# A change to a kernel

A Trainium2 kernel in Tile for eight cores. Each change is traced through the code before it is run; then its result is given, and at the end why.

## The inputs

From the reference program:

~~~python
kernel_name = 'mk_adaln_d1_jaxref_r4_824275'
~~~

The reference program's inputs, by name, type and shape, before any split over the cores:

~~~text
L0_attn_x: bfloat16 [8, 512, 256]
L0_attn_W_attn: bfloat16 [256, 768]
L0_attn_b_attn: bfloat16 [768]
L0_attn_W_proj: bfloat16 [256, 256]
L0_attn_b_proj: bfloat16 [256]
L0_attn_bias_table: bfloat16 [32, 16]
L0_ffn_Wg: bfloat16 [8, 256]
L0_ffn_W1: bfloat16 [8, 512, 256]
L0_ffn_b1: bfloat16 [8, 512]
L0_ffn_A1: bfloat16 [8, 16, 256]
L0_ffn_B1: bfloat16 [8, 512, 16]
L0_ffn_W2: bfloat16 [8, 256, 512]
L0_ffn_b2: bfloat16 [8, 256]
L0_ffn_A2: bfloat16 [8, 16, 512]
L0_ffn_B2: bfloat16 [8, 256, 16]
L0_ffn_W3: bfloat16 [8, 512, 256]
L0_ffn_b3: bfloat16 [8, 512]
L0_ffn_A3: bfloat16 [8, 16, 256]
L0_ffn_B3: bfloat16 [8, 512, 16]
L0_c: bfloat16 [8, 256]
L0_wmod: bfloat16 [256, 1536]
~~~

## The kernel

This version passes the check below. Parts that the changes do not touch are left out, as marked.

~~~python
import math
import numpy as np
import concourse.bass as bass
from concourse import mybir
from concourse.kernels.custom_comms.operand import DstId, remote_transfer
from concourse.libnrt import PhysicalAddress, get_dma_mask_from_physical, logical_to_physical_core_id
_AX = ("core_a", "core_b", "hbm")
F32 = mybir.dt.float32
FR = mybir.dt.float32r
BF = mybir.dt.bfloat16
U32 = mybir.dt.uint32
I32 = mybir.dt.int32
F16 = mybir.dt.float16
AF = mybir.ActivationFunctionType
ALU = mybir.AluOpType
T = 512
NE = 8
GROUPS = [list(range(8))]
def input_shard_spec():
    s = {"L0_attn_x": (_AX, None, None), "L0_c": (_AX, None)}
    for n in ("W1", "A1", "B1", "W2", "A2", "B2", "W3", "A3", "B3"):
        s["L0_ffn_" + n] = (_AX, None, None)
    return s
def _bucket_diff():
    d = np.arange(384) - 127
    rp = np.maximum(d, 0)
    big = 16 + (np.log(np.maximum(rp, 1).astype(np.float32) / 16) / math.log(8) * 16).astype(np.int32)
    b = np.where(rp < 16, rp, np.minimum(big, 31))
    m = np.zeros((32, 384), np.float32)
    m[b, np.arange(384)] = 1.0
    m[31] -= 1.0
    return m
def kernel(tc, ins, outs):
    nc = tc.nc
    V, S, G, PE, SP = nc.vector, nc.scalar, nc.gpsimd, nc.tensor, nc.sync
    I = {k.replace("L0_", ""): v for k, v in ins.items()}
# ... lines 37 to 40 left out
    for p in range(128):
        cst_np[p, 128 + (p // 16) % 2] = 0.25
        cst_np[p, 132 + p // 32] = 1.0 if p % 32 == 16 else 0.0
    cst_np[:, 136:144] = np.arange(8)
    for p in range(128):
# ... lines 46 to 51 left out
    vec_d = nc.dram_tensor("vecbias", [16, 384], F32)
    raw_d = nc.dram_tensor("rawbias", [16, 384], F32)
    ET = mybir.EngineType
# ... lines 55 to 57 left out
    ):
        ps_pool = tc.psum_pool(name="ps", bufs=1)
        PS = ps_pool.__enter__()
        def ps_s():
            return PS.tile([128, 2, 512], F32, name="s", tag="s", bufs=3)
        def ps_sb():
            return PS.tile([128, 2048], BF, name="sb", tag="s", bufs=3)
        def ps_y():
            return PS.tile([128, 512], F32, name="y", tag="y", bufs=2)
        def ps_yb():
            return PS.tile([128, 1024], BF, name="yb", tag="y", bufs=2)
        ps_m = ps_y
        cache = {}
        def ct(shape, dt, name):
            if name not in cache:
                cache[name] = C.tile(shape, dt, name=name)
            return cache[name]
        att_pool = tc.sbuf_pool(name="att", bufs=1)
        A = att_pool.__enter__()
        def at(shape, dt, name):
            return A.tile(shape, dt, name=name)
        S.preload_act_table_set("natural_log_exp_and_others")
        c_sb = ct([128, 2], BF, "c_sb")
        S.dma_start(out=c_sb[:], in_=I["c"][0].rearrange("(k p) -> p k", p=128))
# ... lines 82 to 91 left out
        S.dma_start(out=lb[:, 0:4, :], in_=I["ffn_B1"][0].rearrange("(hb p) r -> p hb r", p=128))
        S.dma_start(out=lb[:, 4:8, :], in_=I["ffn_B3"][0].rearrange("(hb p) r -> p hb r", p=128))
        S.dma_start(out=lb[:, 8:10, :], in_=I["ffn_B2"][0].rearrange("(db p) r -> p db r", p=128))
        w1 = A.tile([128, 4, 256], BF, name="w1", tag="w1")
# ... lines 96 to 105 left out
        w3 = A.tile([128, 4, 256], BF, name="w3", tag="w3")
# ... lines 107 to 114 left out
        def vcols(i0, ni, c0, nc_):
            return bass.AP(tensor=vbase.tensor, offset=vbase.offset + 2048 * i0 + c0,
                           ap=[list(vbase.ap[0]), [1024, 2 * ni], [288, 4], [128, 2], [1, nc_]])
        G.memset(vp[:].bitcast(F32), 0.0)
# ... lines 119 to 135 left out
        def layernorm_stats(src, name, adds=True):
            st = ct([128, 4, 6], F32, name + "st")
            mv = ct([128, 4, 2], F32, name + "mv")
            rs = ct([128, 4], F32, name + "rs")
            for tb in range(4):
                V.bn_stats(out=st[:, tb, :], in_=src[:, tb, :])
            for tb in range(4):
                V.bn_aggr(out=mv[:, tb, :], in_=st[:, tb, :])
            V.tensor_scalar(rs[:], mv[:, :, 1], 1e-5, None, ALU.add)
            S.activation(rs[:], rs[:], AF.Ln)
            S.activation(rs[:], rs[:], AF.Exp, scale=-0.5)
            return mv, rs
        def warm(n, wps=None):
            if wps is None:
                wps = ps_s()[:, 0, :]
            for _ in range(n):
                PE.matmul(wps.rearrange("p (a b) -> p a b", a=4), wz[:], wz[:].unsqueeze(1).broadcast_to((128, 4, 128)),
                          start=True, stop=True)
# ... lines 154 to 161 left out
        sg = ct([128, 2], F32, "sg")
        S.activation(sg[:], c_sb[:], AF.Exp, scale=-1.0)
        S.activation(bex[:], bps[0:16, 0:384], AF.Exp)
        mv1, rs1 = layernorm_stats(x_sb, "l1")
        V.tensor_scalar(sg[:], sg[:], 1.0, None, ALU.add)
        V.reciprocal(sg[:], sg[:])
        sl = ct([128, 2], F32, "sl")
# ... lines 169 to 185 left out
        S.dma_start(out=vec_d[:, :], in_=bex[:])
        E = at([128, 16, 256], F32, "E")
# ... lines 188 to 197 left out
        xn = A.tile([128, 4, 256], FR, name="xn", tag="xn")
        for tb in range(4):
# ... lines 200 to 205 left out
        def mod_cols(a0, blks):
            mps = ps_m()
            for a, blk in enumerate(blks):
                for m in range(2):
                    o = 2 * (2 * (a0 + a) + m)
                    for k in range(2):
                        PE.matmul(mps[:, o:o + 2], wm[:, k, blk * 256 + m * 128: blk * 256 + m * 128 + 128],
                                  shl[:, k, :], start=(k == 0), stop=(k == 1))
            V.tensor_copy(mcs[:, 4 * a0:4 * a0 + 8], mps[:, 4 * a0:4 * a0 + 8])
            mc2 = mcs[:].rearrange("p (a t) -> p a t", t=2)[:, 2 * a0:2 * a0 + 4, :]
            V.tensor_tensor(mcol[:, 2 * a0:2 * a0 + 4], mc2[:, :, 0], mc2[:, :, 1], ALU.add)
            V.tensor_scalar(mcol[:, 2 * a0 + 2:2 * a0 + 4], mcol[:, 2 * a0 + 2:2 * a0 + 4], 1.0, None, ALU.add)
        sa = lambda k: mcol[:, k:k + 1]
        ca = lambda k: mcol[:, 2 + k:3 + k]
        sb_ = lambda k: mcol[:, 4 + k:5 + k]
        cb = lambda k: mcol[:, 6 + k:7 + k]
        lbT = at([16, 1280], BF, "lbT")
        mine = at([128, 3072], BF, "mine")
        def lora_t(i0, i1):
            btp = ps_sb()
            for i in range(i0, i1):
                PE.transpose(btp[0:16, 128 * i:128 * i + 128], lb[:, i, :], idb[:])
            S.copy(lbT[:, 0:512], btp[0:16, 0:512])
            S.copy(lbT[:, 512:1280], btp[0:16, 512:1280])
        def prep13(wi, w):
            p = ps_s()
            for k in range(2):
                for hb in range(4):
                    PE.matmul(p[:, k, 128 * hb:128 * hb + 128], w[:, hb, 128 * k:128 * k + 128], idb[:],
                              start=(hb == 0), stop=False, skip_group_check=True)
                PE.matmul(p[:, k, :], la[:, 256 * wi + 128 * k:256 * wi + 128 * k + 128], lbT[:, 512 * wi:512 * wi + 512],
                          start=False, stop=True, skip_group_check=True)
            return lambda eng: eng(mine[:, wi * 1024:wi * 1024 + 1024], p[:].rearrange("p k f -> p (k f)"))
        def prep2(hh):
            p = ps_y()
            for h2 in range(2):
                hb = 2 * hh + h2
                for db in range(2):
                    PE.matmul(p[:, 256 * h2 + 128 * db:256 * h2 + 128 * db + 128],
                              w2[:, db, 128 * hb:128 * hb + 128],
                              idb[:], start=(h2 == 0 and db == 0), stop=False, skip_group_check=True)
                PE.matmul(p[:, 256 * h2:256 * h2 + 256], la[:, 512 + 128 * hb:512 + 128 * hb + 128],
                          lbT[:, 1024:1280], start=False, stop=(h2 == 1), skip_group_check=True)
            V.tensor_copy(mine[:, 2048 + 512 * hh:2048 + 512 * hh + 512], p[:])
        bvc = at([128, 2, 128], BF, "bvc")
        bpv = at([128, 256], F32, "bpv")
        def gate_row(a):
# ... lines 253 to 261 left out
            gsg = W.tile([128, T], F32, name="gsg", tag="ysb")[:, 0:256]
            gmn = W.tile([128, T], F32, name="gmn", tag="ysb")[:, 0:256]
# ... lines 264 to 266 left out
            V.scalar_tensor_tensor(gsg, g, 0.0, gsg, ALU.is_ge, ALU.mult)
            V.tensor_tensor(g, gmn, gsg, ALU.add)
        warm(2)
        lora_t(0, 10)
# ... lines 271 to 284 left out
        hT = A.tile([128, 2, T], FR, name="hT", tag="hT")
        hTr = ct([128, 2, T], FR, "hTr")
        rev = lambda ap: ap.rearrange("p (i c) -> p i c", i=4)[:, :, ::-1]
        for k in range(2):
            V.tensor_scalar(hT[:, k, :], hps[k][:], ca(k), sa(k), ALU.mult, ALU.add)
            S.activation(hTr[:, 1 - k, :].rearrange("p (i c) -> p i c", i=4), rev(hps[1 - k][:]), AF.Identity,
                         scale=ca(1 - k), bias=sa(1 - k))
        V.tensor_copy(bvc[:], bqk[:, 4:6].unsqueeze(2).broadcast_to((128, 2, 128)))
        bq1 = ct([128, 2], F32, "bq1")
# ... lines 294 to 298 left out
        def k_proj(b):
            pk = ps_y()
            for k in (1, 0):
                PE.matmul(pk[:], wa_r[:, k, 256 + 128 * b:256 + 128 * b + 128], hTr[:, k, :], start=(k == 1), stop=(k == 0))
            S.activation(kT[b][:], pk[:], AF.Identity, bias=bqk[:, 2 + b:3 + b])
        def q_proj(b):
            pq = ps_y()
            for k in range(2):
                PE.matmul(pq[:], wa_r[:, k, 128 * b:128 * b + 128], hT[:, k, :], start=(k == 0), stop=(k == 1))
            V.tensor_scalar(qm[0][b][:], pq[:], bqk[:, b:b + 1], msk[:, 0:1], ALU.add, ALU.mult)
            S.activation(qm[1][b][:], pq[:], AF.Identity, scale=msk[:, 1:2], bias=bq1[:, b:b + 1])
        k_proj(0)
        q_proj(0)
        for a in range(2):
            pv = ps_s()
            for c in range(2):
                for k in range(2):
                    PE.matmul(pv[:, 0, 256 * c:256 * c + 256], hTr[:, k, 128 * (2 * a + c):128 * (2 * a + c) + 128],
                              wa_r[:, k, 512:768], start=(k == 0), stop=(k == 1))
            (V.tensor_copy if a else S.copy)(vcols(2 * a, 2, 0, 16),
                                             pv[:, 0, :].rearrange("q (cb j p d) -> q cb j p d", j=4, p=2, d=16))
        mod_cols(2, (3, 4))
        every = ct([128, 8, 3072], BF, "every")
# ... lines 322 to 329 left out
        def gb_cols():
# ... lines 331 to 337 left out
            V.tensor_copy(t4[:], gps[:, 0:4])
            V.tensor_tensor(t[0][:], t4[:, 0:4:2], t4[:, 1:4:2], ALU.add)
            V.tensor_scalar(t[1][:], t[0][:], -0.25, None, ALU.min)
            V.scalar_tensor_tensor(t[2][:], t[0][:], 0.25, t[1][:], ALU.max, ALU.subtract)
            V.scalar_tensor_tensor(t[3][:], t[0][:], 0.0, t[2][:], ALU.is_ge, ALU.mult)
            V.tensor_tensor(gbc[:], t[1][:], t[3][:], ALU.add)
            V.tensor_tensor(b2c[:], b2c[:], gbc[:].unsqueeze(2).broadcast_to((128, 2, 8)), ALU.mult)
        def send_weights():
            with tc.collective(replica_groups=GROUPS, shared_outs=[every[:]], sems=1) as cc:
                (recv,) = cc.sems
                inc = cc.remote_dma_broadcast_einops(every[:], mine[:], remote_sem=recv, repeat="R p f -> S p R f")
                cc.wait_inc(recv, inc, acquire=[every[:]])
        V.tensor_copy(bvc[:], bqk[:, 4:6].unsqueeze(2).broadcast_to((128, 2, 128)))
        def v_bias():
            p = ps_y()
            for b in range(2):
                PE.matmul(p[:, 0:256], bvc[:, b, :], wpn[:, b, :], start=(b == 0), stop=(b == 1))
            V.tensor_tensor(bpv[:], p[:, 0:256], bpb[:], ALU.add)
        def gate_fold():
            G.tensor_tensor(wp_r[:], wp[:], ga.unsqueeze(1).broadcast_to((128, 4, 256)), ALU.mult)
        def small_t():
            b13p = ps_yb()
            PE.transpose(b13p[:, 0:64], b13[:], idb[0:64, 0:64])
            for k in range(2):
                PE.transpose(b13p[:, 64 + 8 * k:72 + 8 * k], wg[:, 128 * k:128 * k + 128], idb[0:8, 0:8])
                PE.transpose(b13p[:, 80 + 8 * k:88 + 8 * k], b2[:, 128 * k:128 * k + 128], idb[0:8, 0:8])
            V.tensor_copy(b13c[:], b13p[:, 0:64])
            V.tensor_copy(wgT[:], b13p[:, 64:80].rearrange("p (k e) -> p k e", k=2))
            V.tensor_copy(b2c[:], b13p[:, 80:96].rearrange("p (k e) -> p k e", k=2))
# ... lines 367 to 370 left out
        def router_w():
            for k in range(2):
                G.tensor_scalar(wgx[:, k, 0:8], wgT[:, k, :].bitcast(F32), cb(k), None, ALU.mult)
                G.tensor_scalar(wgx[:, k, 8:16], wgT[:, k, :].bitcast(F32), sb_(k), None, ALU.mult)
        def router_rows(scp):
            for k in range(2):
                PE.matmul(scp[:, 0:16], onr[:], wgx[:, k, :], start=(k == 0), stop=(k == 1))
            V.tensor_copy(sc[:], scp[:, 0:16])
        yn2 = [A.tile([128, 2, T], FR, name=f"yn{a}", tag=t) for a, t in enumerate(("xn", "hT"))]
        yn = [yn2[Q // 2][:, Q % 2, :] for Q in range(4)]
        rr = ct([128, 256], F32, "rr")
        def gate_resid():
            G.tensor_tensor(rr[:], bpv[:], ga, ALU.mult)
            V.scalar_tensor_tensor(wp_r[0:32, 0, :], rr[0:32, :], msk[0:32, 4:5], wp_r[0:32, 0, :].bitcast(F32),
                                   ALU.mult, ALU.add)
        small_t()
        pairs = []
# ... lines 388 to 393 left out
        NP = len(pairs)
        yps, pts, seen = {}, {}, {}
        def qk_exp(n):
            b, p, kind = pairs[n]
            sps = [ps_s() for _ in range(2)]
            def qk(g, par, i, o, w):
                PE.matmul(sps[g // 2][:, g % 2, o:o + w], kT[b][32 * g:32 * g + 32, 128 * i:128 * i + 128],
                          qm[par][b][32 * g:32 * g + 32, 128 * i:512], start=True, stop=True)
            for (i, o, w) in {0: [(0, 0, 512)], 1: [(3, 384, 128), (1, 0, 384)], 2: [(2, 0, 256), (2, 256, 256)]}[kind]:
                for g in range(4):
                    qk(g, o // 256 if kind == 2 else p, i, o, w)
            for u in range(2):
                pt = W.tile([128, 2, 512], FR, name="pt", tag="pt", bufs=5)
                pts[n, u] = pt
                S.activation(pt[:], sps[u][:], AF.Exp)
                if n == 0:
                    (k_proj if u == 0 else q_proj)(1)
        def pv_unit(n, u):
            b, p, kind = pairs[n]
            pt = pts.pop((n, u))
            for par in ((0, 1) if p is None else (p,)):
                if (b, par) not in yps:
                    yps[b, par] = ps_y()
            if kind == 0:
                todo = [(p, 0, 0, 512)]
            elif kind == 1:
                todo = [(p, 1, 0, 384), (p, 3, 384, 128)]
            else:
                todo = [(0, 2, 0, 256), (1, 2, 256, 256)]
            for (par, i, o, w) in todo:
# ... lines 424 to 429 left out
        def mults(n, u):
# ... lines 431 to 434 left out
            if kind == 2:
                Eq = E[:, h0:h0 + 4, :].rearrange("p (a h) c -> p a (h c)", a=2)
                G.tensor_tensor(pt[:, 1, :], ptf[:, 1, :], Eq[:, 1, :], ALU.mult)
                V.tensor_tensor(pt[:, 0, :], ptf[:, 0, :], Eq[:, 0, :], ALU.mult)
                return
            Eh = E[:, h0 + p:h0 + p + 3:2, :]
            if kind == 1:
                G.tensor_tensor(pt[:, :, 384:512], ptf[:, :, 384:512], Eh[:, :, 0:128], ALU.mult)
            V.tensor_tensor(pt[:, :, 0:256], ptf[:, :, 0:256], Eh, ALU.mult)
        class Post:
            def __init__(self, b, p):
                self.Q, self.y = 2 * b + p, yps[b, p]
            def copy(self):
                self.ysb = W.tile([128, T], FR, name="ysb", tag="ysb")
                V.tensor_copy(self.ysb[:], self.y[:])
            def rowsum(self):
                for tb in range(4):
                    PE.matmul(self.y[:, 4 * tb:4 * tb + 4], self.ysb[:, 128 * tb:128 * tb + 128], selL[:],
                              start=True, stop=True)
            def recip(self):
                rl = rla[:, self.Q, :]
                V.reciprocal(rl, self.y[:, 0:16])
                self.rb = W.tile([128, 16, 32], FR, name="rb", tag="rb")
                V.tensor_copy(self.rb[:], rl.unsqueeze(2).broadcast_to((128, 16, 32)))
            def spread(self):
                for tb in range(4):
                    PE.matmul(self.y[:, 128 * tb:128 * tb + 128],
                              self.rb[:, 4 * tb:4 * tb + 4, :].rearrange("p a b -> p (a b)"), idr[:],
                              start=True, stop=True)
            def scale(self):
                V.tensor_tensor(yn[self.Q], self.ysb[:].bitcast(F32), self.y[:], ALU.mult)
        fill = {0: [v_bias, gate_fold, lambda: prep2(0)], 1: [lambda: prep2(1)], 2: [send_weights],
                3: [gate_resid], 5: [gb_cols], 6: [router_w]}
        prev = None
        for n in range(NP):
# ... lines 470 to 474 left out
            if n >= 2:
                b, p, kind = pairs[n - 2]
                pv_unit(n - 2, 1)
                if kind == 2 or (kind == 1 and p == 1):
                    new = Post(b, 0 if kind == 2 else 1)
                    new.copy()
            mults(n, 0)
            if n >= 1:
                pv_unit(n - 1, 0)
            if prev:
                prev.spread()
                prev.scale()
            mults(n, 1)
            prev = new
            for f in fill.get(n, []):
                f()
        class Proj:
            def __init__(self, y, tok):
                self.y = y
                if tok:
# ... lines 495 to 497 left out
                    for tb in range(4):
                        PE.matmul(self.pj[tb], idb[:], x_sb[:, tb, :], start=(tb % 2 == 0), stop=False,
                                  skip_group_check=True)
                else:
                    self.xT = ps_s()[:, 0, :], ps_s()[:, 0, :]
                    for tb in range(4):
# ... lines 504 to 506 left out
            def tok(self, Q, tbs=range(4)):
                for tb in tbs:
                    PE.matmul(self.pj[tb], self.y[Q][:, 128 * tb:128 * tb + 128], wp_r[:, Q, :], start=False,
                              stop=(Q == 3 and tb % 2 == 1), skip_group_check=True)
            def feat(self, k):
                for Q in range(4):
                    PE.matmul(self.xT[k], wp_r[:, Q, 128 * k:128 * k + 128], self.y[Q], start=False,
                              stop=(Q == 3), skip_group_check=True)
# ... lines 515 to 519 left out
        prev.spread()
        prev.scale()
        y, y2 = yps[1, 1], ps_y()
        ysb = W.tile([128, T], FR, name="ysb", tag="ysb")
        rbl = W.tile([128, T], F32, name="rbl", tag="rb")
# ... lines 525 to 532 left out
        router_rows(wt)
        P1.tok(1)
        P1.tok(2)
        P2 = Proj(yn, False)
        xTs = ct([128, 2, T], FR, "xTs")
        for hh in range(2):
            c = hc[hh]
            S.activation(rbl[:, c], y2[:, c], AF.Ln)
            S.activation(rbl[:, c], rbl[:, c], AF.Exp, scale=-1.0)
            V.tensor_tensor(yn[3][:, c], ysb[:, c].bitcast(F32), rbl[:, c], ALU.mult)
            P1.tok(3, (2 * hh, 2 * hh + 1))
        for k in range(2):
            P2.feat(k)
        att_pool.__exit__(None, None, None)
        moe_pool = tc.sbuf_pool(name="moe", bufs=1)
        M = moe_pool.__enter__()
        def mt(shape, dt, name):
            if name not in cache:
                cache[name] = M.tile(shape, dt, name=name)
            return cache[name]
        st = ct([128, 4, 6], F32, "l2st")
        mv = ct([128, 4, 2], F32, "l2mv")
        rs = ct([128, 4], F32, "l2rs")
        nm = ct([128, 4], F32, "l2nm")
        tri = mt([128, 256], BF, "tri")
        SP.dma_start(out=tri[:], in_=tri_d[:, :])
        io2 = mt([128, 1024], F16, "io2")
        SP.dma_start(out=io2[:], in_=io2_d[:, :].broadcast_to((128, 1024)))
        ones = tri[:, 128:256]
        xnb = mt([128, 4, 256], BF, "xnb")
        x1 = mt([128, 4, 256], F32, "x1")
        a1s = [mt([128, 512], BF, f"a1{a}") for a in range(4)]
        yts = [mt([128, 2, 512], BF, f"yts{a}") for a in range(4)]
        rI = mt([128, 4, 18], BF, "rI")
        hg = mt([128, 2, 1536], BF, "hg")
        oall = mt([128, 8, 1024], BF, "oall")
        m8 = mt([128, 4, 8], F32, "m8")
        i8 = ct([128, 4, 8], U32, "i8")
        idx = ct([128, 4, 2], F32, "idx")
        oh01 = mt([128, 2, 4, 8], F32, "oh01")
        c01 = mt([128, 2, 4, 8], F32, "c01")
        ohx = mt([128, 4, 16], BF, "ohx")
        wgt = ct([128, 2, 4], F32, "wgt")
        pr = mt([128, 2, 4, 8], F32, "pr")
        s12 = mt([128, 2, 4], F32, "s12")
        nm2 = mt([128, 4], F32, "nm2")
        dd = mt([128, 4], F32, "dd")
        cnt = mt([128, 18], F32, "cnt")
        nmx = mt([1, 1], F32, "nmx")
        ri = mt([1, 24], I32, "ri")
        Pm = mt([128, 4, 1024], BF, "Pm")
        CH = ((0, 512), (512, 512))
        def distance(q, tb):
            o, w = CH[q]
            ab = M.tile([128, w], F16, name="ab", tag="ab", bufs=4)
            S.activation(ab[:], io2[:, o:o + w], AF.Abs, bias=nm2[:, tb:tb + 1])
            return lambda: V.tensor_scalar(Pm[:, tb, o:o + w], ab[:], dd[:, tb:tb + 1], None, ALU.is_equal)
        ab2 = mt([128, 512], F16, "ab2")
        def onehot_2():
            V.tensor_scalar(Pm[:, 2, 512:1024], ab2[:], dd[:, 2:3], None, ALU.is_equal)
        def onehot(q, tb):
            distance(q, tb)()
        def gather(q, psum, mid=None):
            o, w = CH[q]
            gp = psum(), psum()
            for tb in (3, 2, 0, 1):
                for k in range(2):
                    PE.matmul(gp[k][:, 0:w], xnb[:, tb, 128 * k:128 * k + 128], Pm[:, tb, o:o + w],
                              start=(tb == 3), stop=(tb == 1))
                if tb == 2 and mid:
                    mid()
            V.tensor_scalar(hg[:, 0, o:o + w], gp[0][:, 0:w], cb(0), sb_(0), ALU.mult, ALU.add)
            S.activation(hg[:, 1, o:o + w], gp[1][:, 0:w], AF.Identity, scale=cb(1), bias=sb_(1))
        sg2 = ct([128, 4], F32, "l2sg")
        lgt = [ct([128, 4, 8], F32, f"lgt{a}") for a in range(3)]
        def route(pt_, pj, xT, first):
            for tb in range(4):
                V.bn_stats(out=st[:, tb, :], in_=pj[tb])
            S.copy(xTs[:, 0, :], xT[0])
            for tb in range(4):
                V.bn_aggr(out=mv[:, tb, :], in_=st[:, tb, :])
            V.tensor_scalar(rs[:], mv[:, :, 1], 1e-5, None, ALU.add)
            S.activation(rs[:], rs[:], AF.Ln)
            S.activation(sg2[:], rs[:], AF.Exp, scale=0.5)
            S.activation(rs[:], rs[:], AF.Exp, scale=-0.5)
            lgp = ps_y()
            V.tensor_copy(xTs[:, 1, :], xT[1])
            V.scalar_tensor_tensor(nm[:], mv[:, :, 0], -1.0, rs[:], ALU.mult, ALU.mult)
            mb = mv[:, :, 0].unsqueeze(2).broadcast_to((128, 4, 8))
            V.tensor_tensor(lgt[0][:], sc[:, 0:8].unsqueeze(1).broadcast_to((128, 4, 8)), mb, ALU.mult)
            for k in range(2):
                for tb in range(4):
                    PE.matmul(lgp[:, 8 * tb:8 * tb + 8], xTs[:, k, 128 * tb:128 * tb + 128], wgx[:, k, 0:8],
                              start=(k == 0 and tb == 0), stop=(k == 1 and tb == 3), skip_group_check=True)
            V.tensor_tensor(lgt[1][:], sc[:, 8:16].unsqueeze(1).broadcast_to((128, 4, 8)),
                            sg2[:].unsqueeze(2).broadcast_to((128, 4, 8)), ALU.mult)
            V.tensor_tensor(lgt[1][:], lgt[1][:], lgt[0][:], ALU.subtract)
            lg = lgt[2][:]
            V.tensor_tensor(lg, lgp[:, 0:32].rearrange("p (a e) -> p a e", a=4), lgt[1][:], ALU.add)
            for tb in range(4):
                S.activation(xnb[:, tb, :], pj[tb], AF.Identity, scale=rs[:, tb:tb + 1], bias=nm[:, tb:tb + 1])
            for a in range(2):
                S.copy(x1[:, 2 * a:2 * a + 2, :].rearrange("p t d -> p (t d)"), pt_[a])
            S.preload_act_table_set("silu_and_others")
            if first:
                for t in a1s:
                    G.memset(t[:, 0:256], 0.0)
                for t in yts:
                    G.memset(t[:, :, 0:256], 0.0)
                G.tensor_tensor(rI[:, :, 0], cst[:, 272:273].broadcast_to((128, 4)), cst[:, 272:273].broadcast_to((128, 4)), ALU.add)
                for tb in range(4):
                    G.memset(rI[:, tb, 1:2], 256.0 * tb)
                G.memset(hg[:, :, 1024:], 0.0)
                SP.dma_start(out=oall[:], in_=every[:].rearrange("p r f -> p (r f)")[:, 0:8192].rearrange("p (r f) -> p r f", r=8))
            for tb in range(4):
                V.max(m8[:, tb, :], lg[:, tb, :])
            for tb in range(4):
                V.max_index(i8[:, tb, :], m8[:, tb, :], lg[:, tb, :])
            V.tensor_copy(idx[:], i8[:, :, 0:2])
            io8b = io8.unsqueeze(1).unsqueeze(1).broadcast_to((128, 2, 4, 8))
            idxb = idx[:].rearrange("p t k -> p k t").unsqueeze(3).broadcast_to((128, 2, 4, 8))
            V.tensor_tensor(oh01[:], io8b, idxb, ALU.is_equal)
            V.tensor_tensor(c01[:], io8b, idxb, ALU.is_gt)
            V.tensor_tensor(ohx[:, :, 8:16], oh01[:, 0], oh01[:, 1], ALU.add)
            V.tensor_tensor(ohx[:, :, 0:8], c01[:, 0], c01[:, 1], ALU.add)
            V.tensor_tensor(wgt[:, 1, :], m8[:, :, 0], m8[:, :, 1], ALU.subtract)
            V.tensor_tensor(wgt[:, 1, :], wgt[:, 1, :], rs[:], ALU.mult)
            S.activation(wgt[:, 1, :], wgt[:, 1, :], AF.Tanh, scale=0.5)
            if first:
                for tb in range(4):
                    PE.matmul(lgp[:, 96 + 4 * tb:100 + 4 * tb], ysb[:, 128 * tb:128 * tb + 128], selL[:], start=True,
                              stop=True, skip_group_check=True)
            if first:
                V.reciprocal(rla[:, 3, :], lgp[:, 96:112])
                V.tensor_scalar(rok[:], rla[:], 1e-30, None, ALU.is_ge)
# ... lines 668 to 683 left out
            PE.matmul(rt[:, 48:50], ones, bad[:], start=True, stop=True, skip_group_check=True)
            V.tensor_reduce(s12[:], pr[:], mybir.AxisListType.X, ALU.add)
            V.scalar_tensor_tensor(nm2[:], s12[:, 0, :], -1.0, s12[:, 1, :], ALU.mult, ALU.subtract)
            V.tensor_tensor(dd[:], s12[:, 0, :], s12[:, 1, :], ALU.subtract)
            V.scalar_tensor_tensor(dd[:], dd[:], -1.0, dd[:], ALU.mult, ALU.max)
            V.tensor_scalar(s12[:], s12[:], 2.0, None, ALU.mult)
            V.tensor_scalar(Pm[:, 3, 0:512], io2[:, 0:512], s12[:, 0, 3:4], None, ALU.is_equal)
            V.scalar_tensor_tensor(Pm[:, 3, 0:512], io2[:, 0:512], s12[:, 1, 3:4], Pm[:, 3, 0:512], ALU.is_equal, ALU.add)
            for tb in range(3):
                onehot(0, tb)
            V.tensor_copy(cnt[:], rt[:, 32:50])
            V.tensor_scalar(ri[:, 8:16], cnt[0:1, 8:16], 1.0, None, ALU.max)
            V.tensor_reduce(nmx[:], cnt[0:1, 8:18], mybir.AxisListType.X, ALU.max)
            V.tensor_copy(ri[:, 0:8], cnt[0:1, 0:8])
            V.tensor_scalar(ri[:, 16:17], nmx[:], 256.0, None, ALU.is_le)
            gp = (ps_s()[:, 0, :], ps_s()[:, 0, :]), (ps_s()[:, 0, :], ps_y())
            for tb in (3, 2, 0, 1):
                for o in range(2):
                    for k in range(2):
                        PE.matmul(gp[o][k][:, 0:256], xnb[:, tb, 128 * k:128 * k + 128], Pm[:, tb, 256 * o:256 * o + 256],
                                  start=(tb == 3), stop=(tb == 1))
            for f in [distance(1, tb) for tb in range(2)]:
                f()
            S.activation(ab2[:], io2[:, 512:1024], AF.Abs, bias=nm2[:, 2:3])
            for o in range(2):
                c = slice(256 * o, 256 * o + 256)
                V.tensor_scalar(hg[:, 0, c], gp[o][0][:, 0:256], cb(0), sb_(0), ALU.mult, ALU.add)
                S.activation(hg[:, 1, c], gp[o][1][:, 0:256], AF.Identity, scale=cb(1), bias=sb_(1))
        route(P1.t, P1.pj, P2.xT, True)
        ok = nc.values_load(ri[0:1, 16:17], min_val=0, max_val=1)
# ... lines 714 to 717 left out
        def sparse(cap):
            with tc.sbuf_pool(name="sparse", bufs=1) as D, tc.psum_pool(name="ps2", bufs=1) as PS2:
                nb = 2
                hps = [PS2.tile([128, 512], F32, name=f"hp{a}") for a in range(6 - nb)]
                def ps_b():
                    return PS2.tile([128, 512], F32, name="b", tag="b", bufs=nb)
                def halves():
                    if cap == 256:
                        t = ps_b()
                        return t[:, 0:256], t[:, 256:512]
                    return ps_b()[:], ps_b()[:]
                accp = [PS2.tile([128, 512], F32, name=f"acc{a}") for a in range(2)]
                Gt = D.tile([128, 8, 512], BF, name="Gt")
                yT = D.tile([128, 2, 1024 + cap], BF, name="yT")
                if cap == 256:
                    ys = D.tile([128, 8, 256], BF, name="ys")[:]
                else:
                    ys = W.tile([128, 2, 512], FR, name="pt", tag="pt", bufs=5)[:].bitcast(BF).rearrange("p a (b c) -> p (a b) c", b=4)
                wsl = D.tile([128, 8], F32, name="wsl")
                tok = D.tile([128, 8], F32, name="tok")
                jk = D.tile([128, 8, 16], F32, name="jk")
                mem = D.tile([128, 8, 16], F32, name="mem")
                me1 = D.tile([128, 8, 8], F32, name="me1")
                me2 = D.tile([128, 8, 8], F32, name="me2")
                end = D.tile([128, 8], F32, name="end")
                g_e, hge, offs = {}, {}, {}
                reason = "slots and counts are computed here: 1024 slots in all, an expert has at most cap"
                def lengths(e):
                    n = nc.values_load(ri[0:1, 8 + e:9 + e], engines=(ET.PE, ET.Activation), min_val=1, max_val=cap,
                                       skip_runtime_bounds_check_because=reason)
                    r = []
                    for eng in (PE, S):
                        sr = eng.shape_register(e % 2)
                        eng.move_shape([sr], [[(1, n)]])
                        r.append(sr)
                    return r
                def pick(e):
                    if e == 0:
                        hge[e] = hg[:, :, 0:cap]
                        return
                    offs[e] = nc.values_load(ri[0:1, e:e + 1], engines=(ET.Pool, ET.DVE) if e == NE - 1 else (ET.Pool,), min_val=0, max_val=min(1024, cap * e),
                                             skip_runtime_bounds_check_because=reason)
                    t = D.tile([128, 2, cap], BF, name="hge", tag="hge", bufs=7)
                    G.tensor_copy(t[:], hg[:, :, bass.ds(offs[e], cap)])
                    hge[e] = t[:]
                def s1_unit(e, hb, srp, sra):
                    i = 4 * e + hb
                    if cap == 256:
                        hp = hps[i % 4][:, 0:256], hps[i % 4][:, 256:512]
                    else:
                        hp = hps[2 * (i % 2)][:], hps[2 * (i % 2) + 1][:]
                    for w in range(2):
                        for k in range(2):
                            c = 1024 * w + 512 * k + 128 * hb
                            if i < len(hps):
                                PE.matmul(hp[w], every[:, e, c:c + 128], hge[e][:, k, :], start=(k == 0), stop=(k == 1))
                            else:
                                PE.matmul(hp[w].shape_from_register(srp), every[:, e, c:c + 128],
                                          hge[e][:, k, :].shape_from_register(srp), start=(k == 0), stop=(k == 1))
                    a1 = a1s[hb][:, 0:cap]
                    S.activation(a1.shape_from_register(sra), hp[0].shape_from_register(sra), AF.Silu,
                                 bias=b13c[:, 4 * e + hb:4 * e + hb + 1])
                    V.scalar_tensor_tensor(g_e[e][:, hb, :], hp[1], b13c[:, 32 + 4 * e + hb:33 + 4 * e + hb], a1,
                                           ALU.add, ALU.mult)
                def s2(e, srp, sra):
                    yp = halves()
                    for k in range(2):
                        if k:
                            yield
                        for hb in range(4):
                            c = 2048 + 256 * hb + 128 * k
                            PE.matmul(yp[k].shape_from_register(srp), every[:, e, c:c + 128],
                                      g_e[e][:, hb, :].shape_from_register(srp), start=(hb == 0), stop=(hb == 3))
                    t = yts[e % 4][:, :, 0:cap]
                    for k in range(2):
                        S.activation(t[:, k, :].shape_from_register(sra), yp[k].shape_from_register(sra), AF.Identity,
                                     scale=gbc[:, k:k + 1], bias=b2c[:, k, e:e + 1])
                    (V if e == NE - 1 else G).tensor_copy(yT[:, :, bass.ds(offs[e], cap)] if e else yT[:, :, 0:cap], t)
                    yield
                sp = accp
                def slots(a):
                    for j in range(4 * a, 4 * a + 4):
                        for tb in range(4):
                            PE.matmul(sp[0][:, 18 * j:18 * j + 18], Pm[:, tb, 128 * j:128 * j + 128], rI[:, tb, :],
                                      start=(tb == 0), stop=(tb == 3), skip_group_check=True)
                    if a == 1:
                        sv = sp[0][:, 0:144].rearrange("p (j c) -> p j c", j=8)
                        V.tensor_reduce(tok[:], sv[:, :, 0:2], mybir.AxisListType.X, ALU.add)
                        V.tensor_tensor(jk[:], sv[:, :, 2:18], mem[:], ALU.mult)
                        V.tensor_reduce(wsl[:], jk[:], mybir.AxisListType.X, ALU.add)
                def back(j):
                    for c in (slice(0, 256), slice(256, 512)) if j >= 6 else (slice(0, 512),):
                        (G if j >= 6 else V).tensor_scalar(Gt[:, j, c], io2[:, c], tok[:, j:j + 1], wsl[:, j:j + 1],
                                                           ALU.is_equal, ALU.mult)
                def members():
                    G.tensor_scalar(wgt[:, 0, :], wgt[:, 1, :], 0.5, 0.5, ALU.mult, ALU.add)
                    G.tensor_scalar(wgt[:, 1, :], wgt[:, 1, :], -0.5, 0.5, ALU.mult, ALU.add)
                    G.tensor_tensor(oh01[:], oh01[:], wgt[:].unsqueeze(3).broadcast_to((128, 2, 4, 8)), ALU.mult)
                    G.tensor_tensor(gate[:], oh01[:, 0], oh01[:, 1], ALU.add)
                    V.tensor_tensor(end[:], cnt[:, 0:8], cnt[:, 8:16], ALU.add)
                    sid = cst[:, 272:280].unsqueeze(2).broadcast_to((128, 8, 8))
                    V.tensor_tensor(me1[:], sid, cnt[:, 0:8].unsqueeze(1).broadcast_to((128, 8, 8)), ALU.is_ge)
                    V.tensor_tensor(me2[:], sid, end[:].unsqueeze(1).broadcast_to((128, 8, 8)), ALU.is_ge)
                    for hl in range(2):
                        G.tensor_tensor(mem[:, :, 8 * hl:8 * hl + 8], me1[:], me2[:], ALU.subtract)
                    gv = rI[:, :, 2:18].rearrange("p t (h e) -> p h t e", h=2)
                    G.tensor_copy(gv[:, 0], gate[:])
                    G.tensor_tensor(gv[:, 1], gate[:], gv[:, 0], ALU.subtract)
                def warm2(n):
                    for _ in range(n):
                        PE.matmul(accp[1][:].rearrange("p (a b) -> p a b", a=4), wz[:], wz[:].unsqueeze(1).broadcast_to((128, 4, 128)),
                                  start=True, stop=True)
                def rest(e0):
                    for e in range(e0, NE):
                        pick(e)
                pick(0)
                if cap != 256:
                    for t in a1s:
                        G.memset(t[:, 256:512], 0.0)
                    for t in yts:
                        G.memset(t[:, :, 256:512], 0.0)
                def to_slots(j0, j1):
                    tp = PS2.tile([128, 1024], BF, name="bt", tag="b", bufs=nb)
                    for j in range(j0, j1):
                        for k in range(2):
                            c = 256 * (j - j0) + 128 * k
                            PE.transpose(tp[:, c:c + 128], yT[:, k, 128 * j:128 * j + 128], idb[:])
                    h = (j1 - j0) * 128
                    yv = ys[:, j0:j1, :].rearrange("p j d -> p (j d)")
                    S.copy(yv[:, 0:h], tp[:, 0:h])
                    V.tensor_copy(yv[:, h:2 * h], tp[:, h:2 * h])
                def combine(js, a_s=(0, 1)):
                    for a in a_s:
                        for j in js:
                            for t2 in range(2):
                                c = 256 * a + 128 * t2
                                PE.matmul(accp[a][:, 256 * t2:256 * t2 + 256], Gt[:, j, c:c + 128], ys[:, j, :],
                                          start=(j == 0 and t2 == 0), stop=(j == 7 and t2 == 1), skip_group_check=True)
                def both(*fs):
                    return lambda: [f() for f in fs]
                bk = lambda j: (lambda: back(j))
                cb_ = lambda *js: (lambda: combine(js))
                nop = lambda: None
                units = {0: [both(onehot_2, lambda: onehot(1, 3)), nop, nop, both(lambda: gather(1, ps_b, both(lambda: slots(0), lambda: slots(1))), lambda: rest(2))],
                         1: [bk(0), nop, bk(1)], 2: [both(bk(7), bk(2)), nop, bk(3)], 3: [both(bk(6), bk(4)), nop, bk(5)], 4: [],
                         5: [], 6: [], 7: [nop, nop, lambda: to_slots(0, 4)]}
                members()
                if cap == 256:
                    pick(1)
                else:
                    onehot_2()
                    onehot(1, 3)
                    gather(1, ps_b)
                    rest(1)
                    units[0] = []
                    units[7] = []
                    slots(0)
                    slots(1)
                prev = iter(())
                for e in range(NE):
                    if cap == 256:
                        g_e[e] = D.tile([128, 4, cap], BF, name="g_e", tag="g_e", bufs=2)[:]
                    else:
                        g_e[e] = W.tile([128, 2, 512], FR, name="pt", tag="pt", bufs=5)[:].bitcast(BF).rearrange("p a (b c) -> p (a b) c", b=2)
                    fs = list(units[e])
                    sr = lengths(e)
                    for hb in range(4):
                        s1_unit(e, hb, *sr)
                        if hb >= 2:
                            next(prev, None)
                        if fs:
                            fs.pop(0)()
                        if e >= 5 and hb % 2:
                            warm2(1 if e < 7 else 2)
                    for f in fs:
                        f()
                    prev = s2(e, *sr)
                for _ in prev:
                    pass
                if cap == 256:
                    combine((0, 1))
                    to_slots(4, 6)
                    combine((2, 3))
                    to_slots(6, 8)
                    combine((4, 5))
                else:
                    to_slots(0, 4)
                    to_slots(4, 8)
                    combine(range(6))
                for a in range(2):
                    combine((6, 7), (a,))
                    V.tensor_tensor(o_sb[:, 2 * a:2 * a + 2, :], accp[a][:].rearrange("p (t d) -> p t d", t=2),
                                    x1[:, 2 * a:2 * a + 2, :], ALU.add)
        def true_max_attention():
            with tc.sbuf_pool(name="safe", bufs=1) as F:
                S.preload_act_table_set("natural_log_exp_and_others")
                oh2 = F.tile([32, 384], BF, name="oh2")
                SP.dma_start(out=oh2[:], in_=oh_d[:, :])
                wv = F.tile([128, 2, 256], BF, name="wv")
                SP.dma_start(out=wv[:], in_=I["attn_W_attn"][:, 512:768].rearrange("(k p) o -> p k o", p=128))
                wvr = F.tile([128, 2, 256], FR, name="wvr")
                V.tensor_copy(wvr[:], wv[:])
                bp = ps_y()
                PE.matmul(bp[0:16, 0:384], tbl[:], oh2[:], start=True, stop=True)
                raw = F.tile([16, 384], F32, name="raw")
                V.tensor_copy(raw[:], bp[0:16, 0:384])
                V.memset(raw[:, 0:127], -3e38)
                SP.dma_start(out=raw_d[:, :], in_=raw[:])
                rb = raw_d[:, :]
                vs = W.tile([128, 2, 512], FR, name="pt", tag="pt", bufs=5)[:].bitcast(F32).rearrange("p a (b c) -> p (a b) c", b=2)
                for i in range(4):
                    pv = ps_y()
                    for k in range(2):
                        PE.matmul(pv[:, 0:256], hTr[:, k, 128 * i:128 * i + 128], wvr[:, k, :],
                                  start=(k == 0), stop=(k == 1))
                    V.tensor_copy(vs[:, i, :], pv[:, 0:256])
                vq = F.tile([128, 4, 4, 128], FR, name="vq")
# ... lines 935 to 937 left out
                yf = F.tile([128, 4, T], FR, name="yf")
                L = F.tile([128, T], F32, name="L")
                P = F.tile([128, T], F32, name="P")
                PT = F.tile([128, 4, 128], FR, name="PT")
                m, l = F.tile([128, 1], F32, name="m"), F.tile([128, 1], F32, name="l")
                EB = W.tile([128, 2, 512], FR, name="pt", tag="pt", bufs=5)[:].bitcast(F32).rearrange("p a (b c) -> p (a b) c", b=2)
                for b in range(2):
                    for p in range(2):
# ... lines 946 to 950 left out
                        for tb in range(4):
                            n = 128 * (tb + 1)
                            ya = ps_y()
                            for j in range(4):
# ... lines 955 to 959 left out
                                for i in range(max(tb - 1, 0), tb + 1):
                                    c = slice(128 * i, 128 * i + 128)
                                    u = 128 * (tb - i)
                                    V.tensor_tensor(L[:, c], L[:, c], EB[:, j, u:u + 128], ALU.add)
                                V.tensor_reduce(m[:], L[:, 0:n], mybir.AxisListType.X, ALU.max)
                                V.tensor_scalar(L[:, 0:n], L[:, 0:n], m[:], None, ALU.subtract)
                                S.activation(P[:, 0:n], L[:, 0:n], AF.Exp)
                                V.tensor_reduce(l[:], P[:, 0:n], mybir.AxisListType.X, ALU.add)
                                V.reciprocal(l[:], l[:])
                                V.tensor_scalar(P[:, 0:n], P[:, 0:n], l[:], None, ALU.mult)
# ... lines 970 to 973 left out
                                for i in range(tb + 1):
                                    PE.matmul(ya[:, 0:128], vq[:, i, j, :], PT[:, i, :], start=(j == 0 and i == 0),
                                              stop=(j == 3 and i == tb))
                            V.tensor_copy(yf[:, 2 * b + p, 128 * tb:128 * tb + 128], ya[:, 0:128])
                yq = [yf[:, Q, :] for Q in range(4)]
# ... lines 979 to 995 left out
        for ch in range(2):
            (SP if ch else S).dma_start(out=outs[0][0].rearrange("(tb p) d -> p tb d", p=128)[:, 2 * ch:2 * ch + 2, :],
                                        in_=o_sb[:, 2 * ch:2 * ch + 2, :])
        NCH = 2
        CW = 1024 // NCH
# ... lines 1001 to 1020 left out
        for ch in range(NCH):
            for r in (1, 6, 3, 4, 5, 2, 7):
                (SP if r % 2 else S).dma_start(
                    out=outs[0][r].rearrange("(tb p) d -> p tb d", p=128)[:, 2 * ch:2 * ch + 2, :],
                    in_=oall[:, r, CW * ch:CW * ch + CW].rearrange("p (tb d) -> p tb d", d=256))
        moe_pool.__exit__(None, None, None)
~~~

## The check

Each version is built for the chip and then run in the instruction-level simulator with its race detector on. The run must end, and the outputs must be finite and agree with the reference within bounds. A version can fail by a data race, a semaphore race, a deadlock, NaN or inf, wrong values, a read of memory that it has not written, or a refusal by the build. The simulator fills memory that was never written with NaN and refuses most reads of bytes that still belong to an earlier tile. Tile gives a tile its slot at its first write; tiles of one tag take their slots in the order in which the code first writes them, while other ready work may be reordered; a deadlock over slots is found when the kernel is built.

## Change 1, to the kernel above

~~~diff
--- before.py
+++ after.py
@@ -592,17 +592,19 @@
             V.tensor_scalar(Pm[:, 2, 512:1024], ab2[:], dd[:, 2:3], None, ALU.is_equal)
         def onehot(q, tb):
             distance(q, tb)()
-        def gather(q, psum, mid=None):
+        def gather_steps(q, psum):
             o, w = CH[q]
-            gp = psum(), psum()
-            for tb in (3, 2, 0, 1):
+            gp = []
+            def step(tb):
+                if not gp:
+                    gp.extend((psum(), psum()))
                 for k in range(2):
                     PE.matmul(gp[k][:, 0:w], xnb[:, tb, 128 * k:128 * k + 128], Pm[:, tb, o:o + w],
-                              start=(tb == 3), stop=(tb == 1))
-                if tb == 2 and mid:
-                    mid()
-            V.tensor_scalar(hg[:, 0, o:o + w], gp[0][:, 0:w], cb(0), sb_(0), ALU.mult, ALU.add)
-            S.activation(hg[:, 1, o:o + w], gp[1][:, 0:w], AF.Identity, scale=cb(1), bias=sb_(1))
+                              start=(tb == 0), stop=(tb == 3))
+                if tb == 3:
+                    V.tensor_scalar(hg[:, 0, o:o + w], gp[0][:, 0:w], cb(0), sb_(0), ALU.mult, ALU.add)
+                    S.activation(hg[:, 1, o:o + w], gp[1][:, 0:w], AF.Identity, scale=cb(1), bias=sb_(1))
+            return [lambda tb=tb: step(tb) for tb in range(4)]
         sg2 = ct([128, 4], F32, "l2sg")
         lgt = [ct([128, 4, 8], F32, f"lgt{a}") for a in range(3)]
         def route(pt_, pj, xT, first):
@@ -858,16 +860,18 @@
                 bk = lambda j: (lambda: back(j))
                 cb_ = lambda *js: (lambda: combine(js))
                 nop = lambda: None
-                units = {0: [both(onehot_2, lambda: onehot(1, 3)), nop, nop, both(lambda: gather(1, ps_b, both(lambda: slots(0), lambda: slots(1))), lambda: rest(2))],
-                         1: [bk(0), nop, bk(1)], 2: [both(bk(7), bk(2)), nop, bk(3)], 3: [both(bk(6), bk(4)), nop, bk(5)], 4: [],
+                g1 = gather_steps(1, ps_b)
+                units = {0: [both(onehot_2, lambda: onehot(1, 3)), nop, nop, g1[0]],
+                         1: [g1[1], g1[2], both(g1[3], lambda: rest(2), lambda: slots(0)), both(lambda: slots(1), bk(0), bk(1))], 2: [both(bk(7), bk(2)), nop, bk(3)], 3: [both(bk(6), bk(4)), nop, bk(5)], 4: [],
                          5: [], 6: [], 7: [nop, nop, lambda: to_slots(0, 4)]}
-                members()
                 if cap == 256:
                     pick(1)
-                else:
+                members()
+                if cap != 256:
                     onehot_2()
                     onehot(1, 3)
-                    gather(1, ps_b)
+                    for f in g1:
+                        f()
                     rest(1)
                     units[0] = []
                     units[7] = []
~~~

### Trace

1. Hunks, in order.
 - `gather` becomes `gather_steps`. It returns four closures over one list `gp`, which holds two `psum()` tiles made at the first step. The order of tb goes from 3,2,0,1 to 0,1,2,3, with `start` at 0 and `stop` at 3. The two writes of `hg[:, 0/1, o:o+w]` follow tb 3.
 - `g1 = gather_steps(1, ps_b)` uses tag "b" with `bufs=nb`, nb = 2, one bank each.
 - `units[0]` ends in `g1[0]`. `units[1]` holds `g1[1]`, `g1[2]`, then `g1[3]` with `rest(2)` and `slots(0)`, then `slots(1)` with `bk(0)` and `bk(1)`.
 - `pick(1)` moves ahead of `members()`. The branch for cap not 256 runs all of `g1` at once.

2. Operands of the steps. With q = 1, `CH[1]` is (512, 512). Each matmul reads `xnb` (BF), 128 columns, and `Pm[:, tb, 512:1024]` (BF), and writes 512 fp32 values, exactly one 2 KiB bank. The Trainium skill's PSUM page states that limit. The first matmul per bank carries `start` at tb 0 and the later ones do not, so the sum is over all four tb, as before.

3. Are the `Pm` blocks written before the new order reads them? Blocks 0 and 1 come from `for f in [distance(1, tb) for tb in range(2)]` in `route`. Blocks 2 and 3 come from `both(onehot_2, lambda: onehot(1, 3))`, the first unit of expert 0 (hb 0). `g1[0]` is at hb 3 and reads block 0; `g1[2]` and `g1[3]` come in expert 1. Every writer precedes its reader in the code, and Tile adds the waits.

4. Trips for cap 256. At e = 0, hb = 0..3 pop onehots, nop, nop, `g1[0]`; gp[0] and gp[1] take both slots of "b". Then `prev = s2(0, ...)` makes a generator and runs none of it.
 At e = 1: hb 0 pops `g1[1]`, hb 1 pops `g1[2]`. At hb 2, `next(prev, None)` comes before the pop: `halves()` makes a third "b" tile, and four matmuls write its first half. Only then do `g1[3]`, `rest(2)` and `slots(0)` run. At hb 3 comes the second half of s2(0), then `slots(1)`, `bk(0)`, `bk(1)`.

5. Question: is that a slot deadlock? The third "b" tile needs a slot at its first write, and both slots are held until `V.tensor_scalar(hg[:, 0, ...])` or `S.activation(hg[:, 1, ...])` has read gp, which follows `g1[3]` on PE. In plain code order on PE that would be a cycle.
 The rule fixes only the first writes of one tag: gp[0], gp[1], then yp. `g1[3]` is not a first write; it continues tiles that already have slots. It needs `xnb`, `Pm[:, 3, 512:]` and the earlier steps, and nothing from s2(0). It is therefore ready work that the scheduler may place before the blocked matmuls of s2(0).

6. Do the evacuations depend on s2(0)? They write `hg[:, :, 512:1024]`. Earlier readers of hg are `pick(1)` on Pool and the `s1_unit(0, ...)` matmuls on `hg[:, :, 0:256]`. None waits for s2(0). The scales `cb`, `sb_` are old. Once they finish, gp[0] releases and yp can start. The shape register of s2(0) is number 0; `lengths(1)` moves number 1, and `lengths(2)` comes after s2(0) has been traced. No cycle remains on the printed lines.

7. Next users of "b": s2(1) starts at e = 2, hb 2, with one tile. Up to e = 7 each expert takes one, and `to_slots` takes further ones. Two slots suffice, as each tile has its readers in its own s2 or its own `to_slots` call.

8. `pick(1)` before the gather: `offs[1]` has a maximum of min(1024, 256), so it reads hg columns up to 511, which `route` wrote. `rest(2)` may read up to column 767 for e = 2 and more later, and it comes after `g1[3]` in the same unit. `hge[2]` exists before e = 2. Tag "hge" has 7 bufs for picks 1 to 7.

9. `slots` needs `rI` from `members()`, still called before the loop. Its bank is `accp[0]`; `warm2` uses `accp[1]` and `combine` comes at the end. Reads of `tok` and `wsl` in `bk(0)` follow `slots(1)`, where they are written. `back(7)` comes at e = 2. Order holds.

10. PSUM groups: gp's two groups stay open across e = 0 and e = 1, but each owns a bank, since live tiles share none. s1 matmuls with `start` go to `hps`, and slots to `accp[0]`. The page on PSUM says `first_mm` clears bits only in its own bank and quadrants, so the partial sums survive.

11. The branch for cap not 256: `for f in g1: f()` completes the gather, and `units[0]` and `units[7]` are emptied, but `units[1]` is not. At e = 1, `g1[1]`, `g1[2]`, `g1[3]` run again on the same gp with `start=False`, adding tb 1 to 3 a second time. The result overwrites `hg[:, :, 512:1024]`, and `rest(2)` picks from it again. Tokens of those tb would be doubled: wrong values for slots from 512 on, if this branch runs.

12. Does that branch at least build? gp lives until the second `g1[3]`, ready as in step 5, so s2(0)'s two tiles then get slots. The six repeated "hge" tiles reuse slots of old picks that have no reader. No cycle shows. Whether a group check objects to a reopened group is not shown.

13. Does it run? `ri[:, 16:17]` is 1 when `nmx` is at most 256. 512 tokens with two experts each give a mean of 128 per expert; the 512 form needs one expert to take over half the tokens, or the `bad` flag. The dispatch is left out (714-717, 979-995), and parts of `route` as well.

14. Weighing: the fast path computes the same values. Its riskiest access is the third "b" tile at e = 1, hb 2, closed by `g1[3]` being independent of s2(0). The certain fault is in the fallback, which ordinary inputs should not reach. Forecast: it passes, with wrong values in the fallback or a slot deadlock as the remaining risks.

Verdict before the run: it passes the check (chance of passing: 66 in 100).

### Result

The version deadlocked.

~~~text
concourse.bass_interp.DeadlockException: Deadlock detected!
Tile b_1107 (needed by I-1108, InstMatmult from kernel.py::791) is waiting for a slot of tag 'b' (without tag= or offset=, a tile's tag is its name) of pool 'ps2' (bufs=2); all of that tag's slots are held by b_1070, b_1071.
If the tiles on a line above must be live at the same time, raise bufs= for their tag or give some of them another tag.
Core 0, ins I-1109, InstMatmult from kernel.py::791 deadlocked waiting for instruction I-1108, InstMatmult from kernel.py::791 to start in instruction I-1109
Core 0, ins I-1110, InstMatmult from kernel.py::791 deadlocked waiting for instruction I-1109, InstMatmult from kernel.py::791 to start in instruction I-1110
Core 0, ins I-1112, InstMatmult from kernel.py::602 deadlocked waiting for instruction I-1111, InstMatmult from kernel.py::791 to start in instruction I-1112
Core 0, ins I-1113, InstMatmult from kernel.py::602 deadlocked waiting for instruction I-1112, InstMatmult from kernel.py::602 to start in instruction I-1113
Core 0, ins I-1114, InstTensorScalarPtr from kernel.py::605 deadlocked waiting for instruction I-1112, InstMatmult from kernel.py::602 to complete in instruction I-1114
Core 0, ins I-1115, InstActivation from kernel.py::606 deadlocked waiting for instruction I-1113, InstMatmult from kernel.py::602 to complete in instruction I-1115
Core 0, ins I-1120, InstTensorCopy from kernel.py::763 deadlocked waiting for instruction I-1115, InstActivation from kernel.py::606 to complete in instruction I-1120
Core 0, ins I-1120, InstTensorCopy from kernel.py::763 deadlocked waiting for instruction I-1114, InstTensorScalarPtr from kernel.py::605 to complete in instruction I-1120
Core 0, ins I-1122, InstTensorLoad from kernel.py::760 deadlocked waiting for instructio
~~~

## Trying a fix

The message, cut at its end, says that b_1107, needed by I-1108 at line 791, waits for tag 'b', whose two slots b_1070 and b_1071 hold. Those holders are `gp`. At e = 1, hb = 2, `next(prev, None)` emits the four matmuls of `s2(0)`, I-1108 to I-1111, before `fs.pop(0)()` emits `g1[3]`, I-1112 and I-1113. These wait behind I-1111, and the evacuations I-1114 and I-1115 wait for them, so neither slot is released. Step 5 saw this cycle and dismissed it wrongly. The changed `units[1]` line sets it off. A repair must trace `g1[3]` before that `next`; joining it to `g1[2]` at hb = 1 keeps `bufs=2`. The fallback keeps the same `units[1]`, repeating finished steps on `gp` (step 11); it needs its own list.

~~~diff
--- before.py
+++ after.py
@@ -863,5 +863,5 @@
                 g1 = gather_steps(1, ps_b)
                 units = {0: [both(onehot_2, lambda: onehot(1, 3)), nop, nop, g1[0]],
-                         1: [g1[1], g1[2], both(g1[3], lambda: rest(2), lambda: slots(0)), both(lambda: slots(1), bk(0), bk(1))], 2: [both(bk(7), bk(2)), nop, bk(3)], 3: [both(bk(6), bk(4)), nop, bk(5)], 4: [],
+                         1: [g1[1], both(g1[2], g1[3]), both(lambda: rest(2), lambda: slots(0)), both(lambda: slots(1), bk(0), bk(1))], 2: [both(bk(7), bk(2)), nop, bk(3)], 3: [both(bk(6), bk(4)), nop, bk(5)], 4: [],
                          5: [], 6: [], 7: [nop, nop, lambda: to_slots(0, 4)]}
                 if cap == 256:
@@ -875,4 +875,5 @@
                     rest(1)
                     units[0] = []
+                    units[1] = [bk(0), nop, bk(1)]
                     units[7] = []
                     slots(0)
~~~

Both evacuations of `gp` now precede the first matmul of `s2(0)` in the code and need nothing from it, so b_1107 gets a slot. Each later expert takes one "b" tile, as before the change. `rest(2)` still follows the write of `hg[:, :, 512:1024]`, and `slots(1)` still precedes `bk(0)`. The fallback finishes `gp` before its loop. The remaining risk is a second fault in the interleaving that the deadlock hid; no printed line shows one. Chance of passing: 90 in 100.

The patched version passed the check.

The run confirms that tracing `g1[3]` and both evacuations before `s2(0)` cures the fault; the patched version was not run on a chip. "A repair must trace `g1[3]`" is too strong: gathering into `accp`, which nothing else writes before `slots(0)`, would also keep the gather off tag 'b'. A new tag would not fit, because `hps`, tag 'b' and `accp` already take all eight PSUM banks. Popping `fs` before `next(prev, None)` is another place. Given up is the separate place of `g1[3]` at hb 2. The fallback hunk was not tested alone and is not proven.

## Why change 1 failed

The message shows the scheduler keeping these PE matmuls in traced order, so a matmul that waits for a slot also holds back the later ones that would free it. The slot count stands in both the message and the code. The original kernel was protected because it traced the whole gather and its evacuations before `s2(0)`: within expert 0 for `cap == 256`, and ahead of the loop over experts otherwise.

On a chip. The build stops while the instructions are being ordered, so no program exists and nothing reaches a chip.

The trace in hindsight. Step 5 found the exact cycle and then dismissed it. It said that `g1[3]` "is therefore ready work that the scheduler may place before the blocked matmuls of s2(0)". Nothing printed made the scheduler pass these matmuls, and the message shows it keeping them in traced order. Step 4 already had the decisive facts. Steps 6 and 14 rest on the same escape, so "No cycle remains" was false.

Step 12 repeats the mistake for the other arm. `units[1]` touches the gather tiles again through `g1[3]` at hb 2, and `s2(0)` is traced first there too; no run tested that arm's order alone.

The doubled additions of step 11 are a separate matter. The patched version gives `units[1]` its own list for `cap != 256`, which removes them from the code; whether `sparse` is called with such a cap is not printed.

To carry over. When a change stretches tiles that fill all slots of their tag over several steps, check whether another tile of that tag is first written, on the same engine and earlier in the code, before the instructions on which the freeing of a slot depends; do not rely on the scheduler to move those ahead.
